# A change to a kernel

A Trainium2 kernel in raw Bass. Each change is traced through the code before it is run; then its result is given, and at the end why.

## The inputs

From the reference program:

~~~python
kernel_name = 'mk_conv_attn_hybrid_d2_conv_nhwc256_r2_506969'
~~~

The reference program's inputs, by name, type and shape:

~~~text
x: float32 [8, 32, 25, 128]
L0_conv_W_in: float32 [512, 128]
L0_conv_conv_w: float32 [256, 4]
L0_conv_conv_b: float32 [256]
L0_conv_W_xproj: float32 [48, 256]
L0_conv_W_dt: float32 [256, 16]
L0_conv_b_dt: float32 [256]
L0_conv_A_log: float32 [256, 16]
L0_conv_D_skip: float32 [256]
L0_conv_W_out: float32 [128, 256]
L0_conv_ln_w: float32 [128]
L1_attn_W: float32 [128, 384]
L1_attn_proj_w: float32 [128, 128]
L1_attn_proj_b: float32 [128]
L1_ffn_Wr: float32 [128, 8]
L1_ffn_br: float32 [8]
L1_ffn_W1: float32 [8, 128, 256]
L1_ffn_b1: float32 [8, 256]
L1_ffn_W2: float32 [8, 256, 128]
L1_ffn_b2: float32 [8, 128]
L1_ffn_gamma: float32 [128]
L1_ffn_beta: float32 [128]
~~~

## The kernel

This version passes the check below. Parts that the changes do not touch are left out, as marked.

~~~python
import concourse.bass as bass
from concourse import mybir
from contextlib import ExitStack
class Signal:
    def __init__(self, sem, per_turn, primed=0):
        self.sem = sem
        self.per_turn = per_turn
        self.primed = primed
    def at(self, turn, k):
        return turn * self.per_turn + k + self.primed
class Order:
    def __init__(self, sem, per_turn):
        self.sem = sem
        self.per_turn = per_turn
        self.count = 0
    def after(self, engine, turn, ins):
        self.count += 1
        ins.then_inc(self.sem, 1)
        engine.wait_ge(self.sem, turn * self.per_turn + self.count)
def mamba_attention_moe(nc, x, w_in_t, conv_w, conv_b, w_xp_t, w_dt_t, b_dt, a_log, d_skip, w_out_t,
# ... lines 21 to 27 left out
    B, T, J, C = x.shape
    TOK = T * J
    P = 128
# ... lines 31 to 36 left out
    H = 8
    HD = C // H
    NE, _, F = w1.shape
    FC = F // P
    TOPK = 2
    TT = 100
    NT = TOK // TT
    HALF = TOK // 2
    ST = [(k * P, min(P, TOK - k * P)) for k in range((TOK + P - 1) // P)]
    NST = len(ST)
    BANK = 512
# ... lines 48 to 50 left out
    Q_PARTS = [0, 0, 1, 1, 0, 2]
    K_PARTS = [0, 1, 0, 1, 2, 0]
    KST = len(Q_PARTS) * HD
# ... lines 54 to 56 left out
    out_v = out.rearrange("n t j c -> n (t j) c").rearrange("n (k p) c -> n p k c", p=TT)
    ctx = ExitStack()
    with ctx:
        def sb(name, shape, dt=f32):
            return ctx.enter_context(nc.sbuf_tensor(name, shape, dt))
        def sem(name):
            return ctx.enter_context(nc.semaphore(name))
        def sig(name, per_turn=1):
            return Signal(sem(name), per_turn)
        freed = []
        def freeing(name, per_turn=1):
            freed.append(Signal(sem(name), per_turn, primed=1))
            return freed[-1]
# ... lines 70 to 82 left out
        w_r_sb = sb("w_r_sb", [P, NE])
        b_r_sb = sb("b_r_sb", [1, NE])
# ... lines 85 to 90 stand in the diff
        pick_c = sb("pick_c", [C_ROWS, NS, P], bf16)
        x_mean = sb("x_mean", [P, B])
        def by_chunk(name):
            return sb(name, [P, NC_, TOK])
        x_tok = sb("x_tok", [TT, NT, C])
# ... lines 96 to 101 left out
        xnT = sb("xnT", [P, TOK])
        conv_acc, z_act, xc, dt_sb, sp_e, sp_l = map(by_chunk, ("conv_acc", "z_act", "xc", "dt_sb", "sp_e", "sp_l"))
# ... lines 104 to 110 stand in the diff
        hst = sb("hst", [P, 2, TOK])
        g = sb("g", [P, 2, TOK])
        x_sum = sb("x_sum", [TT, NT, C])
        rms_v = sb("rms_v", [TT, 3, NT])
        def over(tile, size, rows=P, **dims):
            spec = " ".join(dims)
            return tile[0:rows, :, :].rearrange("p a b -> p (a b)")[:, 0:size].rearrange(f"p ({spec}) -> p {spec}", **dims)
        sq = over(sp_e, NT * C, rows=TT, k=NT, c=C)
        o_rms = over(z_act, NT * C, rows=TT, k=NT, c=C)
        def norm_tiles(name):
            return {k: sb(f"{name}_{k}", [TT, a, NT]) if k != "stats" else sb(f"{name}_{k}", [TT, NT, a])
                    for k, a in (("stats", 6), ("mv", 3), ("r", 2))}
# ... lines 123 to 142 stand in the diff
        oT = part_rest
        o_tok_v = o_tok[:, :, :, :].rearrange("p h i d -> p h (i d)")
# ... lines 145 to 157 stand in the diff
        top_w = sb("top_w", [B, 4])
        w_diag = sb("w_diag", [B, B, TOPK])
        w_all = sb("w_all", [P, B * TOPK])
        idx = sb("idx", [1, B * TOPK], u32)
        PS = ctx.enter_context(nc.psum_tensor("PS", [P, 8 * BANK], f32))
        def bank(b, cols=BANK):
            return PS[:, b * BANK:b * BANK + cols]
        def wide(b):
            return PS[:, b * BANK:b * BANK + TOK]
        def halves(b):
            return PS[:, b * BANK:(b + 2) * BANK].rearrange("p (a t) -> p a t", a=2)[:, :, 0:HALF]
# ... lines 169 to 175 stand in the diff
        fT_dram = nc.dram_tensor("fT_dram", (B, P, TOK), f32).ap()
        top_dram = nc.dram_tensor("top_dram", (B, TOPK), u32).ap()
# ... lines 178 to 203 left out
        sp_ln = sig("sp_ln")
        dt_ready = sig("dt_ready")
# ... lines 206 to 212 stand in the diff
        cb_up = sig("cb_up", NSTEP)
        g_ready = sig("g_ready", NSTEP)
        y_up = sig("y_up", NSTEP)
# ... lines 216 to 232 left out
        NSTK = 2 * len(Q_PARTS)
        stacks_in = sig("stacks_in", 16 * NSTK)
# ... lines 235 to 249 stand in the diff
        oT_up = sig("oT_up")
        oT_ready = sig("oT_ready")
        proj_up = sig("proj_up")
        t2_ready = freeing("t2_ready")
# ... lines 254 to 266 left out
        top_ready = sem("top_ready")
        top_moved = sem("top_moved")
# ... lines 269 to 300 stand in the diff
            return acc, kt, q, 4 * (acc // 2) + q, (acc % 2) * HALF
        NW = [0]
        @block.sync
        def _(sp):
            def load(dst, src):
                NW[0] += 16
                sp.dma_start(dst, src).then_inc(weights_in, 16)
# ... lines 308 to 328 left out
            def turn(n, m):
# ... lines 330 to 340 left out
                if n is not None:
# ... lines 342 to 345 left out
                    sp.dma_start(fT_dram[bass.ds(n, 1)].rearrange("o p f -> (o p) f"), fT[:, :]).then_inc(f_out.sem, 16)
# ... lines 347 to 349 left out
            turn(B - 1, None)
            sp.wait_ge(top_ready, 1)
            sp.dma_start(top_dram, top_i[:, 0:TOPK]).then_inc(top_moved, 16)
            sp.wait_ge(top_moved, 16)
# ... lines 354 to 376 stand in the diff
            nc.gpsimd.memset(w_dt_sb[:, :], 0.0).then_inc(weights_set, 1)
            nc.gpsimd.memset(ones[:, :], 1.0)
            nc.gpsimd.memset(neg_half[:, :], -0.5)
            pool_order.after(pool, 0, nc.gpsimd.memset(ident[:, :], 0.0))
# ... lines 381 to 390 left out
            def rsqrt(out_, in_):
                return nc.gpsimd.tensor_tensor(out_, in_, neg_half[0:in_.shape[0], 0:in_.shape[1]], ALU.pow)
            def turn(n, m):
                if m is not None:
# ... lines 395 to 404 left out
                    rsqrt(rms_v[:, 2, :], rms_v[:, 1, :]).then_inc(rms_ready.sem, 1)
                if n is not None:
                    pool.wait_ge(ln2_var.sem, ln2_var.at(n, 1))
                    rsqrt(norm2["r"][:, 1, :], norm2["r"][:, 0, :]).then_inc(ln2_std.sem, 1)
                if m is not None:
                    pool.wait_ge(ln1_var.sem, ln1_var.at(m, 1))
                    rsqrt(norm1["r"][:, 1, :], norm1["r"][:, 0, :]).then_inc(ln1_std.sem, 1)
            turn(None, 0)
# ... lines 413 to 430 stand in the diff
            act_order.after(act, 0, nc.scalar.activation(a_sb[:, :, :], a_sb[:, :, :], ACT.Exp))
            nc.scalar.mul(a_sb[:, :, :], a_sb[:, :, :], -1.0).then_inc(a_exp, 1)
# ... lines 433 to 437 left out
            def turn(n, m):
# ... lines 439 to 458 left out
                if m is not None:
# ... lines 460 to 473 left out
                    nc.scalar.activation(sp_l[:, :, :], sp_e[:, :, :], ACT.Ln, bias=1.0).then_inc(sp_ln.sem, 1)
                    act.wait_ge(dt_ready.sem, dt_ready.at(m, 1))
                for i in range(NSTEP):
                    if m is not None:
                        ck, s = divmod(i, NS)
                        if i >= 2:
                            act.wait_ge(scan_done.sem, scan_done.at(m, i - 1))
                        nc.scalar.activation(dA[:, i % 2, :].rearrange("p (j t) -> p j t", t=T)[:, :, 1:T],
# ... lines 482 to 499 stand in the diff
                    act.wait_ge(out_up.sem, out_up.at(m, 1))
                    nc.scalar.activation(sq[:, :, :], tokens(2), ACT.Square).then_inc(rms_sq.sem, 1)
                if n is not None:
                    act.wait_ge(oT_up.sem, oT_up.at(n, 1))
                    nc.scalar.copy(oT[:, :].rearrange("p (a t) -> p a t", a=2), halves(4)).then_inc(oT_ready.sem, 1)
# ... lines 505 to 507 left out
                if m is not None:
                    act.wait_ge(ln1T_up.sem, ln1T_up.at(m, 1))
                    nc.scalar.copy(lnT[:, :].rearrange("p (a t) -> p a t", a=2), halves(0)).then_inc(ln1T_ready.sem, 1)
# ... lines 511 to 513 left out
            turn(B - 1, None)
            for i in range(3):
# ... lines 516 to 542 stand in the diff
                dve_order_rt.after(dve, 0, nc.vector.tensor_tensor(
                    pick_c[:, :, :], pick_c[:, :, :],
                    ident[0:C_ROWS, 32 * q:32 * q + NS].unsqueeze(2).to_broadcast([C_ROWS, NS, P]), ALU.add))
            nc.vector.memset(w_diag[:, :, :], 0.0).then_inc(consts_dve, 1)
            dve.wait_ge(weights_in, NW[0])
            def norm_stats(then, tiles, src, eps):
                stats, mv, r = tiles["stats"], tiles["mv"], tiles["r"]
                for k in range(NT):
                    last = nc.vector.bn_stats(stats[:, k, :], src[:, k, :])
                then(last)
                even_m, even_m2, odd_m, odd_m2 = (stats[:, :, c] for c in (1, 2, 4, 5))
                nc.vector.tensor_tensor(mv[:, 0, :], even_m, odd_m, ALU.add)
                nc.vector.tensor_tensor(mv[:, 1, :], even_m, odd_m, ALU.subtract)
                then(nc.vector.tensor_tensor(mv[:, 2, :], even_m2, odd_m2, ALU.add))
                nc.vector.tensor_scalar(mv[:, 0, :], mv[:, 0, :], 0.5, None, ALU.mult)
                nc.vector.scalar_tensor_tensor(mv[:, 1, :], mv[:, 1, :], 0.25, mv[:, 1, :], ALU.mult, ALU.mult)
                then(nc.vector.tensor_scalar(mv[:, 2, :], mv[:, 2, :], 1.0 / C, eps, ALU.mult, ALU.add))
                return nc.vector.tensor_tensor(r[:, 0, :], mv[:, 2, :], mv[:, 1, :], ALU.add)
            def norm_apply(tiles, src, dst):
                for k in range(NT):
                    last = nc.vector.tensor_scalar(dst[:, k, :], src[:, k, :], tiles["mv"][:, 0, k:k + 1],
                                                   tiles["r"][:, 1, k:k + 1], ALU.subtract, ALU.mult)
                return last
            def turn(n, m):
# ... lines 567 to 570 left out
                def athen(ins):
                    dve_order_a.after(dve, n, ins)
# ... lines 573 to 598 left out
                if m is not None:
# ... lines 600 to 602 left out
                    for ck in range(NC_):
# ... lines 604 to 607 left out
                        for back in range(1, TAPS):
                            ins = nc.vector.scalar_tensor_tensor(
# ... lines 610 to 635 left out
                for i in range(NSTEP):
                    if m is not None:
# ... lines 638 to 646 left out
                        nc.vector.tensor_tensor(g[:, i % 2, :], hst[:, i % 2, :], wide(2), ALU.mult).then_inc(g_ready.sem, 1)
                    if n is not None:
                        for j in max_share(i):
                            kt, h = divmod(j, H)
                            rows = ST[kt][1]
# ... lines 652 to 667 stand in the diff
                        dve.wait_ge(y_up.sem, y_up.at(m, i + 1))
                        mthen(nc.vector.scalar_tensor_tensor(xc[:, ck, :], xc[:, ck, :], d_skip_sb[:, ck:ck + 1], wide(0),
                                                             ALU.mult, ALU.add))
                        nc.vector.tensor_tensor(conv_acc[:, ck, :].rearrange("p (t j) -> p j t", j=J),
                                                xc[:, ck, :].rearrange("p (j t) -> p j t", j=J),
# ... lines 673 to 679 stand in the diff
                    mthen(nc.vector.reduce_sum(rms_v[:, 0, :], sq[:, :, :], X))
                    nc.vector.tensor_scalar(rms_v[:, 1, :], rms_v[:, 0, :], 1.0 / C, 1e-6, ALU.mult, ALU.add).then_inc(ms_ready.sem, 1)
                if n is not None:
                    dve.wait_ge(oTok_up.sem, oTok_up.at(n, 1))
                    for b in range(4):
                        src = PS[0:TT, (4 + b) * BANK:(5 + b) * BANK].rearrange("p (k d) -> p k d", d=32)
                        last = nc.vector.reciprocal(o_rec[:, 16 * b:16 * (b + 1)], src[:, :, HD])
                    athen(last)
                    for b in range(4):
                        src = PS[0:TT, (4 + b) * BANK:(5 + b) * BANK].rearrange("p (k d) -> p k d", d=32)
                        rec = o_rec[:, 16 * b:16 * (b + 1)].unsqueeze(2).to_broadcast([TT, 16, HD])
                        last = nc.vector.tensor_tensor(o_tok[:, :, 2 * b:2 * b + 2, :].rearrange("p h i d -> p i h d"),
# ... lines 692 to 754 left out
            for k in range(TOPK):
                last = nc.vector.tensor_scalar(w_diag[:, :, k], ident[0:B, 0:B], top_w[:, 2 + k:3 + k], None, ALU.mult)
            last.then_inc(w_diag_ready, 1)
# ... lines 758 to 785 stand in the diff
            pe.wait_ge(consts_pool, 1)
            pe.wait_ge(consts_dve, 1)
            pe.wait_ge(weights_in, NW[0])
            def channel_major(src, b):
                for k in range(NT):
                    a, o = divmod(k * TT, HALF)
                    last = nc.tensor.transpose(PS[:, (b + a) * BANK + o:(b + a) * BANK + o + TT], src[:, k, :], ident[0:TT, 0:TT])
                return last
            def over_spans(b, lhsT, rhs, start=True, stop=True):
                for at, width in SPANS:
                    last = nc.tensor.matmul(PS[:, b * BANK + at:b * BANK + at + width], lhsT, rhs[:, at:at + width],
                                            start=start, stop=stop)
                return last
            def turn(n, m):
# ... lines 800 to 805 left out
                def max_scores(j):
                    kt, h = divmod(j, H)
                    at, rows = ST[kt]
# ... lines 809 to 811 left out
                    if j >= 2:
                        pe.wait_ge(smax_read.sem, smax_read.at(n, j - 1))
                    b = 4 + 2 * (j % 2)
                    for o, width in SPANS:
# ... lines 816 to 834 stand in the diff
                                     q_stack[:, h, q0:q0 + HALF], start=True, stop=True).then_inc(s_up.sem, 1)
                if n is not None:
                    pe.wait_ge(ln1T_ready.sem, ln1T_ready.at(n, 1))
                    pe.wait_ge(mean_read.sem, mean_read.at(n, 0))
                    over_spans(4, w_qkv_sb[:, 0:C], lnT).then_inc(q_up.sem, 1)
                    over_spans(6, w_qkv_sb[:, C:2 * C], lnT).then_inc(k_up.sem, 1)
# ... lines 841 to 854 left out
                if m is not None:
# ... lines 856 to 867 left out
                    for at, width in SPANS:
                        for ck in range(NC_):
                            last = nc.tensor.matmul(PS[:, at:at + width], w_xp_sb[:, ck, :],
# ... lines 871 to 878 left out
                for i in range(NSTEP):
                    if m is not None:
                        if i >= 1:
                            pe.wait_ge(g_ready.sem, g_ready.at(m, i))
                        over_spans(2, pick_c[:, i % NS, :], c_parts).then_inc(cb_up.sem, 1)
                        if i >= 1:
                            sum_states(i - 1)
# ... lines 886 to 904 stand in the diff
                    pe.wait_ge(o_copied.sem, o_copied.at(n, 4))
                    for k in range(NT):
                        for gr in range(2):
                            o = 4 * BANK + k * 2 * P + gr * P
                            last = nc.tensor.transpose(PS[0:TT, o:o + P], o_raw[:, gr, k:TOK:NT], ident[:, :])
                    last.then_inc(oTok_up.sem, 1)
                if m is not None:
                    pe.wait_ge(y_ready.sem, y_ready.at(m, NC_))
                    for k in range(NT):
                        for ck in range(NC_):
                            last = nc.tensor.matmul(PS[0:TT, 2 * BANK + k * C:2 * BANK + (k + 1) * C], conv_acc[:, ck, k * TT:(k + 1) * TT],
                                                    w_out_sb[:, ck, :], start=(ck == 0), stop=(ck == NC_ - 1))
                    last.then_inc(out_up.sem, 1)
                if n is not None:
# ... lines 919 to 928 left out
                    for k in range(NT):
                        last = nc.tensor.matmul(bank(6, 1), f_tok[:, k, :], ones[0:TT, 0:1], start=(k == 0), stop=(k == NT - 1))
# ... lines 931 to 938 left out
            pe.wait_ge(mean_read.sem, mean_read.at(B, 0))
            nc.tensor.matmul(PS[0:B, 0:NE], x_mean[:, :], w_r_sb[:, :], start=True, stop=False)
            nc.tensor.matmul(PS[0:B, 0:NE], ones[0:1, 0:B], b_r_sb[:, :], start=False, stop=True).then_inc(logits_up, 1)
            pe.wait_ge(routed, 1)
            nc.tensor.matmul(PS[0:B, BANK:BANK + NE], ones[0:B, 0:B], rt[:, 3, :], start=True, stop=True).then_inc(loads_up, 1)
            pe.wait_ge(w_diag_ready, 1)
# ... lines 945 to 967 stand in the diff
          'L1_ffn_gamma', 'L1_ffn_beta']
_TRANSPOSED = ('L0_conv_W_in', 'L0_conv_W_xproj', 'L0_conv_W_dt', 'L0_conv_W_out')
_BY_PARTITION = ('L0_conv_conv_b', 'L0_conv_b_dt', 'L0_conv_D_skip', 'L1_ffn_b1')
def kernel(**inputs):
# ... lines 972 to 977 left out
    for name in _NAMES:
# ... lines 979 to 985 left out
        args.append(nc.dram_tensor(f"in_{name}", a.shape, _mybir.dt.from_np(a.dtype), kind="ExternalInput").ap())
# ... lines 987 to 991 left out
~~~

## The check

Each version is built for the chip and then run in the instruction-level simulator with its race detector on. The run must end, and the outputs must be finite and agree with the reference within bounds. A version can fail by a data race, a semaphore race, a deadlock, NaN or inf, wrong values, a read of memory that it has not written, or a refusal by the build. The simulator fills memory that was never written with NaN and refuses most reads of bytes that still belong to an earlier tile.

## Change 1, to the kernel above

~~~diff
--- before.py
+++ after.py
@@ -85,6 +85,7 @@
         gamma_sb = sb("gamma_sb", [TT, C])
         beta_sb = sb("beta_sb", [TT, C])
         ident = sb("ident", [P, P])
+        ident_bf = sb("ident_bf", [P, P], bf16)
         group_avg = sb("group_avg", [P, P])
         ones = sb("ones", [P, P])
         neg_half = sb("neg_half", [P, NT])
@@ -104,7 +105,7 @@
         xd = sb("xd", [P, TOK])
         c_mid = sb("c_mid", [C_ROWS, TOK], bf16)
         c_parts = sb("c_parts", [C_ROWS, TOK], bf16)
-        NBB = 4
+        NBB = 3
         b_all = sb("b_all", [P, NBB, TOK])
         dbu = sb("dbu", [P, 2, TOK])
         dA = sb("dA", [P, 2, TOK])
@@ -123,20 +124,21 @@
         norm1 = norm_tiles("norm1")
         norm2 = norm_tiles("norm2")
         t1 = sb("t1", [TT, NT, C])
-        ln1_tok = sb("ln1_tok", [TT, NT, C])
+        ln1_tok = over(sp_l, NT * C, rows=TT, k=NT, c=C)
         lnT = sb("lnT", [P, TOK])
         q_part = sb("q_part", [P, 3, TOK], bf16)
         k_part = sb("k_part", [P, 3, TOK], bf16)
         part_rest = sb("part_rest", [P, TOK])
         c_rest = part_rest[0:C_ROWS, :]
         v_ext = sb("v_ext", [P, NST, H, 32])
-        NPROB = 4
+        NPROB = 8
         probs = sb("probs", [P, NPROB, HALF])
         q_stack = sb("q_stack", [KST + 3, H, TOK], bf16)
         k_stack = sb("k_stack", [KST + 3, H, TOK], bf16)
         q_max = sb("q_max", [P, NST, H])
-        m_row = sb("m_row", [H, TOK])
-        m_part = sb("m_part", [H, 3, TOK], bf16)
+        q_max_rest = sb("q_max_rest", [P, NST, H])
+        q_max_parts = sb("q_max_parts", [P, NST, H, 3], bf16)
+        m_rows = sb("m_rows", [H * 3, TOK], bf16)
         o_raw = sb("o_raw", [P, 2, TOK])
         o_rec = sb("o_rec", [TT, NT * H])
         o_tok = sb("o_tok", [TT, H, NT, HD])
@@ -145,13 +147,21 @@
         t2 = sb("t2", [TT, NT, C])
         f_tok = sb("f_tok", [TT, NT, C])
         fT = sb("fT", [P, TOK])
-        w1_e = over(conv_acc, TOPK * F, k=TOPK, f=F)
-        w2_e = over(dt_sb, TOPK * F, k=TOPK, a=FC, c=C)
-        w2_s = over(xc, TOPK * F, k=TOPK, a=FC, c=C)
-        hidden = [over(t, 2 * TOK, a=2, t=TOK)[:, i, :] for t in (sp_e, sp_l) for i in range(2)]
-        b1_e = sb("b1_e", [P, TOPK, FC])
-        b2_e = sb("b2_e", [1, TOPK, C])
-        b2_s = sb("b2_s", [1, C])
+        def pair(tile, size, rows=P, **dims):
+            both = over(tile, 2 * size, rows, z=2, **{"s": size})
+            spec = " ".join(dims)
+            return [both[:, z, :].rearrange(f"p ({spec}) -> p {spec}", **dims) for z in range(2)]
+        w1_e = pair(conv_acc, TOPK * F, k=TOPK, f=F)
+        w2_e = pair(dt_sb, TOPK * F, k=TOPK, a=FC, c=C)
+        w2_s = pair(xc, TOPK * F, k=TOPK, a=FC, c=C)
+        fT_e = [dbu[:, z, :] for z in range(2)]
+        hidden = [[t[:, i, :] for t in tiles for i in range(2)] for tiles in ((dA, hst), (g, sp_e))]
+        f_e = pair(probs, NT * C, rows=TT, k=NT, c=C)
+        t2_e = pair(b_all, NT * C, rows=TT, k=NT, c=C)
+        fin_e = [x_tok, x_sum]
+        b1_e = [sb(f"b1_e{z}", [P, TOPK, FC]) for z in range(2)]
+        b2_e = [sb(f"b2_e{z}", [1, TOPK, C]) for z in range(2)]
+        b2_s = [sb(f"b2_s{z}", [1, C]) for z in range(2)]
         rt = sb("rt", [NE, 16, NE])
         top_v = sb("top_v", [B, 8])
         top_i = sb("top_i", [B, 8], u32)
@@ -169,7 +179,6 @@
         def tokens(b):
             return PS[0:TT, b * BANK:(b + 2) * BANK].rearrange("p (k c) -> p k c", c=C)
         parts_dram = nc.dram_tensor("parts_dram", (2, P, 3, TOK), bf16).ap()
-        max_dram = nc.dram_tensor("max_dram", (H, 3, TOK), bf16).ap()
         b_dram = nc.dram_tensor("b_dram", (NS, TOK), f32).ap()
         t2_dram = nc.dram_tensor("t2_dram", (B, TT, NT * C), f32).ap()
         f_dram = nc.dram_tensor("f_dram", (B, TT, NT * C), f32).ap()
@@ -206,7 +215,7 @@
         u_ready = sig("u_ready")
         c_ready = sig("c_ready")
         NSTEP = NC_ * NS
-        b_in = [sig(f"b_in{k}", 16 * NSTEP // NBB) for k in range(NBB)]
+        b_in = [sig(f"b_in{k}", 16 * len(range(k, NSTEP, NBB))) for k in range(NBB)]
         dbu_ready = sig("dbu_ready", NSTEP)
         dA_ready = sig("dA_ready", NSTEP)
         scan_done = sig("scan_done", NSTEP)
@@ -235,15 +244,15 @@
         NMAX = NST * H
         smax_up = sig("smax_up", NMAX)
         smax_read = sig("smax_read", NMAX)
+        max_split = sig("max_split")
         maxT_up = sig("maxT_up")
-        m_parts = sig("m_parts")
-        max_out = sig("max_out", 16)
-        max_in = sig("max_in", 16 * 3)
+        m_rows_ready = sig("m_rows_ready")
+        max_in = sig("max_in", 16 * H)
         NUNIT = 2 * 2 * NST * 4
         PER_ACC = NST * 4
         s_up = sig("s_up", NUNIT)
         probs_ready = sig("probs_ready", NUNIT)
-        pv_up = sig("pv_up", NUNIT)
+        pv_up = sig("pv_up", NUNIT // 4)
         o_copied = sig("o_copied", 4)
         oTok_up = sig("oTok_up")
         o_tok_ready = sig("o_tok_ready")
@@ -269,32 +278,39 @@
         w_diag_ready = sem("w_diag_ready")
         w_all_up = sem("w_all_up")
         w_all_ready = sem("w_all_ready")
-        e_w1_in = sig("e_w1_in", 16 * (2 * TOPK + 1))
-        e_w2_in = sig("e_w2_in", 16 * 2 * TOPK)
-        e_res_in = sig("e_res_in", 16 * 2)
-        e_w2_scaled = freeing("e_w2_scaled")
-        h_up = sig("h_up", TOPK * FC)
-        h_ready = freeing("h_ready", TOPK * FC)
-        y_e_up = freeing("y_e_up")
-        res_read = freeing("res_read")
-        lnf_var = sig("lnf_var")
-        lnf_std = sig("lnf_std")
-        lnf_ready = sig("lnf_ready")
-        fin_ready = freeing("fin_ready")
-        out_stored = freeing("out_stored", 16)
+        def sigs(name, per_turn=1):
+            return [sig(f"{name}{z}", per_turn) for z in range(2)]
+        def freeings(name, per_turn=1):
+            return [freeing(f"{name}{z}", per_turn) for z in range(2)]
+        e_w1_in = sigs("e_w1_in", 16 * (2 * TOPK + 1))
+        e_w2_in = sigs("e_w2_in", 16 * 2 * TOPK)
+        e_res_in = sigs("e_res_in", 16 * 2)
+        e_w2_scaled = freeings("e_w2_scaled")
+        h_up = sigs("h_up", TOPK * FC)
+        h_ready = freeings("h_ready", TOPK * FC)
+        y_e_up = freeings("y_e_up")
+        res_read = freeings("res_read")
+        lnf_var = sigs("lnf_var")
+        lnf_std = sigs("lnf_std")
+        lnf_ready = sigs("lnf_ready")
+        gamma_read = freeings("gamma_read")
+        fin_ready = freeings("fin_ready")
+        out_stored = freeings("out_stored", 16)
         dve_order_m = Order(sem("dve_order_m"), 26)
-        dve_order_a = Order(sem("dve_order_a"), 12)
+        dve_order_a = Order(sem("dve_order_a"), 11)
         dve_order_rt = Order(sem("dve_order_rt"), 0)
-        dve_order_e = Order(sem("dve_order_e"), 5)
+        dve_order_e = Order(sem("dve_order_e"), 10)
         act_order = Order(sem("act_order"), 0)
         pool_order = Order(sem("pool_order"), 0)
         pool_order_e = Order(sem("pool_order_e"), 2)
         block = ctx.enter_context(nc.Block())
+        MAX_STEPS = 12
+        UNIT_FROM = MAX_STEPS + 2
         def max_share(i):
-            return range(i * 2 * NMAX // NSTEP, min((i + 1) * 2 * NMAX // NSTEP, NMAX))
+            return range(i * NMAX // MAX_STEPS, (i + 1) * NMAX // MAX_STEPS) if i < MAX_STEPS else range(0)
         def unit_share(i):
-            j = i - NSTEP // 2
-            return range(j * 2 * NUNIT // NSTEP, (j + 1) * 2 * NUNIT // NSTEP) if j >= 0 else range(0)
+            j, steps = i - UNIT_FROM, NSTEP - UNIT_FROM
+            return range(j * NUNIT // steps, (j + 1) * NUNIT // steps) if j >= 0 else range(0)
         def unit(i):
             acc, rest = divmod(i, PER_ACC)
             kt, q = divmod(rest, 4)
@@ -354,23 +370,24 @@
             sp.dma_start(idx[:, :], top_dram.rearrange("(o b) k -> o (b k)", o=1)).then_inc(top_moved, 16)
             sp.wait_ge(top_moved, 32)
             sp.wait_ge(f_out.sem, f_out.at(B, 0))
-            with nc.sync.Fori(0, B) as n:
-                sp.wait_ge(h_ready.sem, h_ready.at(n, 0))
-                sp.dma_start(fT[:, :], fT_dram[bass.ds(n, 1)].rearrange("o p f -> (o p) f")).then_inc(e_w1_in.sem, 16)
-                experts = []
-                for k in range(TOPK):
-                    e = nc.sync.value_load(idx[0:1, bass.ds(n * TOPK + k, 1)], min_val=0, max_val=NE - 1)
-                    experts.append(e)
-                    sp.dma_start(w1_e[:, k, :], w1[bass.ds(e, 1)].rearrange("o d f -> (o d) f")).then_inc(e_w1_in.sem, 16)
-                    sp.dma_start(b1_e[:, k, :], b1[bass.ds(e, 1)].rearrange("o p c -> (o p) c")).then_inc(e_w1_in.sem, 16)
-                sp.wait_ge(e_w2_scaled.sem, e_w2_scaled.at(n, 0))
-                for k, e in enumerate(experts):
-                    sp.dma_start(w2_e[:, k, :, :], w2[bass.ds(e, 1)].rearrange("o (c p) d -> (o p) c d", p=P)).then_inc(e_w2_in.sem, 16)
-                    sp.dma_start(b2_e[:, k, :], b2[bass.ds(e, 1)]).then_inc(e_w2_in.sem, 16)
-                sp.wait_ge(res_read.sem, res_read.at(n, 0))
-                sp.dma_start(f_tok[:, :, :].rearrange("p k c -> p (k c)"), f_dram[bass.ds(n, 1)].rearrange("o p f -> (o p) f")).then_inc(e_res_in.sem, 16)
-                sp.wait_ge(fin_ready.sem, fin_ready.at(n, 0))
-                sp.dma_start(t2[:, :, :].rearrange("p k c -> p (k c)"), t2_dram[bass.ds(n, 1)].rearrange("o p f -> (o p) f")).then_inc(e_res_in.sem, 16)
+            with nc.sync.Fori(0, B // 2) as n:
+                for z in range(2):
+                    bt = n * 2 + z
+                    sp.wait_ge(h_ready[z].sem, h_ready[z].at(n, 0))
+                    sp.dma_start(fT_e[z], fT_dram[bass.ds(bt, 1)].rearrange("o p f -> (o p) f")).then_inc(e_w1_in[z].sem, 16)
+                    experts = []
+                    for k in range(TOPK):
+                        e = nc.sync.value_load(idx[0:1, bass.ds(bt * TOPK + k, 1)], min_val=0, max_val=NE - 1)
+                        experts.append(e)
+                        sp.dma_start(w1_e[z][:, k, :], w1[bass.ds(e, 1)].rearrange("o d f -> (o d) f")).then_inc(e_w1_in[z].sem, 16)
+                        sp.dma_start(b1_e[z][:, k, :], b1[bass.ds(e, 1)].rearrange("o p c -> (o p) c")).then_inc(e_w1_in[z].sem, 16)
+                    sp.wait_ge(e_w2_scaled[z].sem, e_w2_scaled[z].at(n, 0))
+                    for k, e in enumerate(experts):
+                        sp.dma_start(w2_e[z][:, k, :, :], w2[bass.ds(e, 1)].rearrange("o (c p) d -> (o p) c d", p=P)).then_inc(e_w2_in[z].sem, 16)
+                        sp.dma_start(b2_e[z][:, k, :], b2[bass.ds(e, 1)]).then_inc(e_w2_in[z].sem, 16)
+                    sp.wait_ge(fin_ready[z].sem, fin_ready[z].at(n, 0))
+                    sp.dma_start(f_e[z].rearrange("p k c -> p (k c)"), f_dram[bass.ds(bt, 1)].rearrange("o p f -> (o p) f")).then_inc(e_res_in[z].sem, 16)
+                    sp.dma_start(t2_e[z].rearrange("p k c -> p (k c)"), t2_dram[bass.ds(bt, 1)].rearrange("o p f -> (o p) f")).then_inc(e_res_in[z].sem, 16)
         @block.gpsimd
         def _(pool):
             nc.gpsimd.memset(w_xp_sb[:, :, :], 0.0)
@@ -413,18 +430,21 @@
             with nc.gpsimd.Fori(0, B - 1) as n:
                 turn(n, n + 1)
             turn(B - 1, None)
-            with nc.gpsimd.Fori(0, B) as n:
-                pool.wait_ge(lnf_var.sem, lnf_var.at(n, 1))
-                rsqrt(norm1["r"][:, 1, :], norm1["r"][:, 0, :]).then_inc(lnf_std.sem, 1)
-                pool.wait_ge(lnf_ready.sem, lnf_ready.at(n, 1))
-                pool.wait_ge(out_stored.sem, out_stored.at(n, 0))
+            with nc.gpsimd.Fori(0, B // 2) as n:
                 pool_order_e.count = 0
-                pool_order_e.after(pool, n, nc.gpsimd.tensor_tensor(
-                    o_rms[:, :, :], ln1_tok[:, :, :], gamma_sb[:, :].unsqueeze(1).to_broadcast([TT, NT, C]), ALU.mult))
-                pool_order_e.after(pool, n, nc.gpsimd.tensor_tensor(
-                    o_rms[:, :, :], o_rms[:, :, :], beta_sb[:, :].unsqueeze(1).to_broadcast([TT, NT, C]), ALU.add))
-                pool.wait_ge(e_res_in.sem, e_res_in.at(n, 32))
-                nc.gpsimd.tensor_tensor(o_rms[:, :, :], o_rms[:, :, :], t2[:, :, :], ALU.add).then_inc(fin_ready.sem, 1)
+                for z in range(2):
+                    pool.wait_ge(lnf_var[z].sem, lnf_var[z].at(n, 1))
+                    rsqrt(norm1["r"][:, 1, :], norm1["r"][:, 0, :]).then_inc(lnf_std[z].sem, 1)
+                    fin = fin_e[z][:, :, :]
+                    pool.wait_ge(lnf_ready[z].sem, lnf_ready[z].at(n, 1))
+                    pool.wait_ge(out_stored[z].sem, out_stored[z].at(n, 0))
+                    nc.gpsimd.tensor_tensor(fin, ln1_tok, gamma_sb[:, :].unsqueeze(1).to_broadcast([TT, NT, C]),
+                                            ALU.mult).then_inc(gamma_read[z].sem, 1)
+                    pool.wait_ge(gamma_read[z].sem, gamma_read[z].at(n, 1))
+                    pool_order_e.after(pool, n, nc.gpsimd.tensor_tensor(
+                        fin, fin, beta_sb[:, :].unsqueeze(1).to_broadcast([TT, NT, C]), ALU.add))
+                    pool.wait_ge(e_res_in[z].sem, e_res_in[z].at(n, 32))
+                    nc.gpsimd.tensor_tensor(fin, fin, t2_e[z], ALU.add).then_inc(fin_ready[z].sem, 1)
         @block.scalar
         def _(act):
             act.wait_ge(weights_in, NW[0])
@@ -482,18 +502,17 @@
                                              dt_sb[:, ck, :].rearrange("p (j t) -> p j t", t=T)[:, :, 1:T],
                                              ACT.Exp, scale=a_sb[:, ck, s:s + 1]).then_inc(dA_ready.sem, 1)
                     if n is not None:
-                        if i == NSTEP // 2 - 1:
-                            act.wait_ge(m_parts.sem, m_parts.at(n, 1))
-                            act.dma_start(max_dram, m_part[:, :, :]).then_inc(max_out.sem, 16)
-                            act.wait_ge(max_out.sem, max_out.at(n, 16))
-                            for a in range(3):
-                                act.dma_start(q_stack[KST + a:KST + a + 1, :, :],
-                                              max_dram[:, a, :].rearrange("(o h) t -> o h t", o=1)).then_inc(max_in.sem, 16)
+                        if i == MAX_STEPS:
+                            act.wait_ge(maxT_up.sem, maxT_up.at(n, 1))
+                            nc.scalar.copy(m_rows[:, :], PS[0:3 * H, 4 * BANK:4 * BANK + TOK]).then_inc(m_rows_ready.sem, 1)
+                            act.wait_ge(m_rows_ready.sem, m_rows_ready.at(n, 1))
+                            for h in range(H):
+                                act.dma_start(q_stack[KST:KST + 3, h, :], m_rows[3 * h:3 * (h + 1), :]).then_inc(max_in.sem, 16)
                         for j in unit_share(i):
                             rows = ST[unit(j)[1]][1]
                             act.wait_ge(s_up.sem, s_up.at(n, j + 1))
-                            if j >= NPROB:
-                                act.wait_ge(pv_up.sem, pv_up.at(n, j - NPROB + 1))
+                            if j >= NPROB and j % 4 == 0:
+                                act.wait_ge(pv_up.sem, pv_up.at(n, (j - NPROB) // 4 + 1))
                             nc.scalar.activation(probs[0:rows, j % NPROB, :], bank(4 + j % 2, HALF)[0:rows], ACT.Exp,
                                                  scale=ATT_SCALE).then_inc(probs_ready.sem, 1)
                 if m is not None:
@@ -516,27 +535,34 @@
                 act.wait_ge(rt_ready, i + 1)
                 src, dst = [(rt[:, 1, :], rt[:, 2, :]), (rt[:, 5, :], rt[:, 6, :]), (top_w[:, 0:1], top_w[:, 1:2])][i]
                 nc.scalar.activation(dst, src, ACT.Exp).then_inc(rt_exp, 1)
-            with nc.scalar.Fori(0, B) as n:
-                act.wait_ge(e_w1_in.sem, e_w1_in.at(n, e_w1_in.per_turn))
-                act.wait_ge(y_e_up.sem, y_e_up.at(n, 0))
-                for i in range(TOPK * FC):
-                    k, fc = divmod(i, FC)
-                    act.wait_ge(h_up.sem, h_up.at(n, i + 1))
-                    nc.scalar.activation(hidden[i], wide(2 * (i % 2)), ACT.Gelu, bias=b1_e[:, k, fc:fc + 1]).then_inc(h_ready.sem, 1)
-                act.wait_ge(fin_ready.sem, fin_ready.at(n, 1))
-                act.dma_start(out_v[bass.ds(n, 1)].rearrange("o p k c -> (o p) k c"), o_rms[:, :, :]).then_inc(out_stored.sem, 16)
-            act.wait_ge(out_stored.sem, out_stored.at(B, 0))
+            with nc.scalar.Fori(0, B // 2) as n:
+                for z in range(2):
+                    act.wait_ge(e_w1_in[z].sem, e_w1_in[z].at(n, e_w1_in[z].per_turn))
+                    act.wait_ge(y_e_up[z].sem, y_e_up[z].at(n, 0))
+                    for i in range(TOPK * FC):
+                        k, fc = divmod(i, FC)
+                        act.wait_ge(h_up[z].sem, h_up[z].at(n, i + 1))
+                        nc.scalar.activation(hidden[z][i], wide(2 * (i % 2)), ACT.Gelu, bias=b1_e[z][:, k, fc:fc + 1]).then_inc(h_ready[z].sem, 1)
+                    if z == 1:
+                        act.wait_ge(fin_ready[0].sem, fin_ready[0].at(n, 1))
+                        act.dma_start(out_v[bass.ds(n * 2, 1)].rearrange("o p k c -> (o p) k c"), fin_e[0][:, :, :]).then_inc(out_stored[0].sem, 16)
+                act.wait_ge(fin_ready[1].sem, fin_ready[1].at(n, 1))
+                act.dma_start(out_v[bass.ds(n * 2 + 1, 1)].rearrange("o p k c -> (o p) k c"), fin_e[1][:, :, :]).then_inc(out_stored[1].sem, 16)
+            for z in range(2):
+                act.wait_ge(out_stored[z].sem, out_stored[z].at(B // 2, 0))
         @block.vector
         def _(dve):
             for signal in freed:
                 dve.sem_inc(signal.sem, 1)
             nc.vector.memset(dA[:, :, :], 0.0)
             nc.vector.memset(probs[:, :, :], 0.0)
+            nc.vector.memset(q_max[:, :, :], 0.0)
             nc.vector.memset(k_stack[KST:KST + 3, :, :], 1.0)
             nc.vector.memset(v_ext[:, 0:NST - 1, :, :], 1.0)
             dve_order_rt.after(dve, 0, nc.vector.memset(v_ext[:, NST - 1, :, :], 0.0))
             nc.vector.memset(v_ext[0:ST[-1][1], NST - 1, :, :], 1.0)
             dve.wait_ge(consts_pool, 1)
+            nc.vector.tensor_copy(ident_bf[:, :], ident[:, :])
             dve_order_rt.after(dve, 0, nc.vector.tensor_copy(
                 pick_c[:, :, :], ident[0:C_ROWS, 0:NS].unsqueeze(2).to_broadcast([C_ROWS, NS, P])))
             for q in range(1, 3):
@@ -652,16 +678,16 @@
                             dve.wait_ge(smax_up.sem, smax_up.at(n, j + 1))
                             nc.vector.tensor_reduce(q_max[0:rows, kt, h:h + 1], wide(4 + 2 * (j % 2))[0:rows], axis=X,
                                                     op=ALU.max, negate=True).then_inc(smax_read.sem, 1)
-                        if i == NSTEP // 2 - 1:
-                            dve.wait_ge(maxT_up.sem, maxT_up.at(n, 1))
-                            athen(nc.vector.tensor_copy(m_row[:, :], PS[0:H, 4 * BANK:4 * BANK + TOK]))
-                            athen(nc.vector.tensor_copy(m_part[:, 0, :], m_row[:, :]))
-                            athen(nc.vector.tensor_tensor(m_row[:, :], m_row[:, :], m_part[:, 0, :], ALU.subtract))
-                            athen(nc.vector.tensor_copy(m_part[:, 1, :], m_row[:, :]))
-                            nc.vector.tensor_tensor(m_part[:, 2, :], m_row[:, :], m_part[:, 1, :], ALU.subtract).then_inc(m_parts.sem, 1)
+                        if i == MAX_STEPS - 1:
+                            dve.wait_ge(smax_read.sem, smax_read.at(n, NMAX))
+                            athen(nc.vector.tensor_copy(q_max_parts[:, :, :, 0], q_max[:, :, :]))
+                            athen(nc.vector.tensor_tensor(q_max_rest[:, :, :], q_max[:, :, :], q_max_parts[:, :, :, 0], ALU.subtract))
+                            athen(nc.vector.tensor_copy(q_max_parts[:, :, :, 1], q_max_rest[:, :, :]))
+                            nc.vector.tensor_tensor(q_max_parts[:, :, :, 2], q_max_rest[:, :, :], q_max_parts[:, :, :, 1],
+                                                    ALU.subtract).then_inc(max_split.sem, 1)
                         for acc in range(4):
-                            if i == min(NSTEP // 2 + (acc + 1) * NSTEP // 8, NSTEP - 1) and acc < 3:
-                                dve.wait_ge(pv_up.sem, pv_up.at(n, (acc + 1) * PER_ACC))
+                            if (acc + 1) * PER_ACC + 1 in unit_share(i - 1):
+                                dve.wait_ge(pv_up.sem, pv_up.at(n, (acc + 1) * PER_ACC // 4))
                                 nc.vector.tensor_copy(o_raw[:, acc // 2, (acc % 2) * HALF:(acc % 2 + 1) * HALF],
                                                       bank(6 + acc % 2, HALF)).then_inc(o_copied.sem, 1)
                     if m is not None and s == NS - 1:
@@ -673,7 +699,7 @@
                                                 z_act[:, ck, :].rearrange("p (j t) -> p j t", j=J),
                                                 ALU.mult).then_inc(y_ready.sem, 1)
                 if n is not None:
-                    dve.wait_ge(pv_up.sem, pv_up.at(n, 4 * PER_ACC))
+                    dve.wait_ge(pv_up.sem, pv_up.at(n, PER_ACC))
                     nc.vector.tensor_copy(o_raw[:, 1, HALF:TOK], bank(7, HALF)).then_inc(o_copied.sem, 1)
                 if m is not None:
                     dve.wait_ge(rms_sq.sem, rms_sq.at(m, 1))
@@ -758,28 +784,30 @@
             dve.wait_ge(w_all_up, 1)
             nc.vector.tensor_copy(w_all[:, :], bank(2, B * TOPK)).then_inc(w_all_ready, 1)
             dve.wait_ge(w_all_ready, 1)
-            with nc.vector.Fori(0, B) as n:
+            with nc.vector.Fori(0, B // 2) as n:
                 dve_order_e.count = 0
                 def ethen(ins):
                     dve_order_e.after(dve, n, ins)
-                dve.wait_ge(e_w2_in.sem, e_w2_in.at(n, e_w2_in.per_turn))
-                dve.wait_ge(y_e_up.sem, y_e_up.at(n, 0))
-                ethen(nc.vector.tensor_scalar(b2_s[:, :], b2_e[:, 0, :], w_all[0:1, bass.ds(n * TOPK, 1)], None, ALU.mult))
-                ethen(nc.vector.scalar_tensor_tensor(b2_s[:, :], b2_e[:, 1, :], w_all[0:1, bass.ds(n * TOPK + 1, 1)], b2_s[:, :],
-                                                     ALU.mult, ALU.add))
-                for k in range(TOPK):
-                    last = nc.vector.tensor_scalar(w2_s[:, k, :, :], w2_e[:, k, :, :], w_all[:, bass.ds(n * TOPK + k, 1)],
-                                                   None, ALU.mult)
-                last.then_inc(e_w2_scaled.sem, 1)
-                dve.wait_ge(e_res_in.sem, e_res_in.at(n, 32))
-                dve.wait_ge(y_e_up.sem, y_e_up.at(n, 1))
-                nc.vector.tensor_tensor(t1[:, :, :], f_tok[:, :, :], tokens(4), ALU.add).then_inc(res_read.sem, 1)
-                dve.wait_ge(res_read.sem, res_read.at(n, 1))
-                norm_stats(ethen, norm1, t1, 1e-5).then_inc(lnf_var.sem, 1)
-                dve.wait_ge(lnf_std.sem, lnf_std.at(n, 1))
-                dve.wait_ge(fin_ready.sem, fin_ready.at(n, 0))
-                norm_apply(norm1, t1, ln1_tok).then_inc(lnf_ready.sem, 1)
-                dve.wait_ge(lnf_ready.sem, lnf_ready.at(n, 1))
+                for z in range(2):
+                    weight = [bass.ds(n * 2 * TOPK + z * TOPK + k, 1) for k in range(TOPK)]
+                    dve.wait_ge(e_w2_in[z].sem, e_w2_in[z].at(n, e_w2_in[z].per_turn))
+                    dve.wait_ge(y_e_up[z].sem, y_e_up[z].at(n, 0))
+                    ethen(nc.vector.tensor_scalar(b2_s[z][:, :], b2_e[z][:, 0, :], w_all[0:1, weight[0]], None, ALU.mult))
+                    ethen(nc.vector.scalar_tensor_tensor(b2_s[z][:, :], b2_e[z][:, 1, :], w_all[0:1, weight[1]], b2_s[z][:, :],
+                                                         ALU.mult, ALU.add))
+                    for k in range(TOPK):
+                        last = nc.vector.tensor_scalar(w2_s[z][:, k, :, :], w2_e[z][:, k, :, :], w_all[:, weight[k]],
+                                                       None, ALU.mult)
+                    last.then_inc(e_w2_scaled[z].sem, 1)
+                    dve.wait_ge(e_res_in[z].sem, e_res_in[z].at(n, 32))
+                    dve.wait_ge(y_e_up[z].sem, y_e_up[z].at(n, 1))
+                    nc.vector.tensor_tensor(t1[:, :, :], f_e[z], tokens(4 + 2 * z), ALU.add).then_inc(res_read[z].sem, 1)
+                    dve.wait_ge(res_read[z].sem, res_read[z].at(n, 1))
+                    norm_stats(ethen, norm1, t1, 1e-5).then_inc(lnf_var[z].sem, 1)
+                    dve.wait_ge(lnf_std[z].sem, lnf_std[z].at(n, 1))
+                    dve.wait_ge(gamma_read[1 - z].sem, gamma_read[1 - z].at(n, z))
+                    norm_apply(norm1, t1, ln1_tok).then_inc(lnf_ready[z].sem, 1)
+                    dve.wait_ge(lnf_ready[z].sem, lnf_ready[z].at(n, 1))
             assert dve_order_e.count == dve_order_e.per_turn, dve_order_e.count
         @block.tensor
         def _(pe):
@@ -816,19 +844,22 @@
                         last = nc.tensor.matmul(PS[0:rows, b * BANK + o:b * BANK + o + width], q_stack[0:KST, h, at:at + rows],
                                                 k_stack[0:KST, h, o:o + width], start=True, stop=True)
                     last.then_inc(smax_up.sem, 1)
-                def times_v(j):
-                    acc, kt, q, h, _ = unit(j)
-                    pe.wait_ge(probs_ready.sem, probs_ready.at(n, j + 1))
-                    if acc >= 2 and j % PER_ACC == 0:
-                        pe.wait_ge(o_copied.sem, o_copied.at(n, acc - 1))
-                    nc.tensor.matmul(PS[32 * q:32 * (q + 1), (6 + acc % 2) * BANK:(6 + acc % 2) * BANK + HALF],
-                                     v_ext[:, kt, h, :], probs[:, j % NPROB, :],
-                                     start=(kt == 0), stop=(kt == NST - 1)).then_inc(pv_up.sem, 1)
+                def four_times_v(group):
+                    for j in range(4 * group, 4 * group + 4):
+                        acc, kt, q, h, _ = unit(j)
+                        if q == 0:
+                            pe.wait_ge(probs_ready.sem, probs_ready.at(n, j + 4))
+                            if acc >= 2 and kt == 0:
+                                pe.wait_ge(o_copied.sem, o_copied.at(n, acc - 1))
+                        last = nc.tensor.matmul(PS[32 * q:32 * (q + 1), (6 + acc % 2) * BANK:(6 + acc % 2) * BANK + HALF],
+                                                v_ext[:, kt, h, :], probs[:, j % NPROB, :],
+                                                start=(kt == 0), stop=(kt == NST - 1))
+                    last.then_inc(pv_up.sem, 1)
                 def scores(j):
                     _, kt, _, h, q0 = unit(j)
                     at, rows = ST[kt]
                     if j == 0:
-                        pe.wait_ge(max_in.sem, max_in.at(n, 16 * 3))
+                        pe.wait_ge(max_in.sem, max_in.at(n, 16 * H))
                     if j >= 2:
                         pe.wait_ge(probs_ready.sem, probs_ready.at(n, j - 1))
                     nc.tensor.matmul(bank(4 + j % 2, HALF)[0:rows], k_stack[:, h, at:at + rows],
@@ -886,19 +917,19 @@
                     if n is not None:
                         for j in max_share(i):
                             max_scores(j)
-                        if i == NSTEP // 2 - 1:
-                            pe.wait_ge(smax_read.sem, smax_read.at(n, NMAX))
+                        if i == MAX_STEPS:
+                            pe.wait_ge(max_split.sem, max_split.at(n, 1))
                             for k, (at, rows) in enumerate(ST):
-                                last = nc.tensor.transpose(PS[0:H, 4 * BANK + at:4 * BANK + at + rows], q_max[0:rows, k, :],
-                                                           ident[0:rows, 0:rows])
+                                last = nc.tensor.matmul(PS[0:3 * H, 4 * BANK + at:4 * BANK + at + rows],
+                                                        q_max_parts[0:rows, k, :, :].rearrange("p h a -> p (h a)"),
+                                                        ident_bf[0:rows, 0:rows], start=True, stop=True)
                             last.then_inc(maxT_up.sem, 1)
                         for j in unit_share(i):
                             scores(j)
-                            if j >= 2:
-                                times_v(j - 2)
-                if n is not None:
-                    times_v(NUNIT - 2)
-                    times_v(NUNIT - 1)
+                            if j % 4 == 1 and j >= 4:
+                                four_times_v(j // 4 - 1)
+                if n is not None:
+                    four_times_v(NUNIT // 4 - 1)
                 if m is not None:
                     sum_states(NSTEP - 1)
                 if n is not None:
@@ -945,23 +976,24 @@
             nc.tensor.matmul(bank(2, B * TOPK), ones[0:B, :], w_diag[:, :, :].rearrange("p b k -> p (b k)"),
                              start=True, stop=True).then_inc(w_all_up, 1)
             pe.wait_ge(w_all_ready, 1)
-            with nc.tensor.Fori(0, B) as n:
-                pe.wait_ge(e_w1_in.sem, e_w1_in.at(n, e_w1_in.per_turn))
-                for i in range(TOPK * FC):
-                    k, fc = divmod(i, FC)
-                    if i >= 2:
-                        pe.wait_ge(h_ready.sem, h_ready.at(n, i - 1))
-                    over_spans(2 * (i % 2), w1_e[:, k, fc * P:(fc + 1) * P], fT).then_inc(h_up.sem, 1)
-                pe.wait_ge(h_ready.sem, h_ready.at(n, TOPK * FC))
-                pe.wait_ge(e_w2_scaled.sem, e_w2_scaled.at(n, 1))
-                pe.wait_ge(res_read.sem, res_read.at(n, 0))
-                for kt in range(NT):
-                    o = 4 * BANK + kt * C
+            with nc.tensor.Fori(0, B // 2) as n:
+                for z in range(2):
+                    pe.wait_ge(e_w1_in[z].sem, e_w1_in[z].at(n, e_w1_in[z].per_turn))
                     for i in range(TOPK * FC):
-                        nc.tensor.matmul(PS[0:TT, o:o + C], hidden[i][:, kt * TT:(kt + 1) * TT], w2_s[:, i // FC, i % FC, :],
-                                         start=(i == 0), stop=False)
-                    last = nc.tensor.matmul(PS[0:TT, o:o + C], ones[0:1, 0:TT], b2_s[:, :], start=False, stop=True)
-                last.then_inc(y_e_up.sem, 1)
+                        k, fc = divmod(i, FC)
+                        if i >= 2:
+                            pe.wait_ge(h_ready[z].sem, h_ready[z].at(n, i - 1))
+                        over_spans(2 * (i % 2), w1_e[z][:, k, fc * P:(fc + 1) * P], fT_e[z]).then_inc(h_up[z].sem, 1)
+                    pe.wait_ge(h_ready[z].sem, h_ready[z].at(n, TOPK * FC))
+                    pe.wait_ge(e_w2_scaled[z].sem, e_w2_scaled[z].at(n, 1))
+                    pe.wait_ge(res_read[z].sem, res_read[z].at(n, 0))
+                    for kt in range(NT):
+                        o = (4 + 2 * z) * BANK + kt * C
+                        for i in range(TOPK * FC):
+                            nc.tensor.matmul(PS[0:TT, o:o + C], hidden[z][i][:, kt * TT:(kt + 1) * TT], w2_s[z][:, i // FC, i % FC, :],
+                                             start=(i == 0), stop=False)
+                        last = nc.tensor.matmul(PS[0:TT, o:o + C], ones[0:1, 0:TT], b2_s[z][:, :], start=False, stop=True)
+                    last.then_inc(y_e_up[z].sem, 1)
 _NAMES = ['x', 'L0_conv_W_in', 'L0_conv_conv_w', 'L0_conv_conv_b', 'L0_conv_W_xproj', 'L0_conv_W_dt', 'L0_conv_b_dt',
           'L0_conv_A_log', 'L0_conv_D_skip', 'L0_conv_W_out', 'L0_conv_ln_w', 'L1_attn_W', 'L1_attn_proj_w',
           'L1_attn_proj_b', 'L1_ffn_Wr', 'L1_ffn_br', 'L1_ffn_W1', 'L1_ffn_b1', 'L1_ffn_W2', 'L1_ffn_b2',
~~~

### Trace

**Step 1. Hunks in order.**
- `ident_bf` is added. `NBB` goes 4 to 3, with `b_all` and `b_in` following.
- `ln1_tok` becomes an overlay on `sp_l`. `NPROB` goes 4 to 8. `m_row`, `m_part` and `max_dram` go; `q_max_rest`, `q_max_parts` and `m_rows` come.
- Expert buffers become pairs laid over `conv_acc`, `dt_sb`, `xc`, `dbu`, `dA`, `hst`, `g`, `sp_e`, `probs`, `b_all`, `x_tok` and `x_sum`.
- Semaphores: `max_split`, `m_rows_ready`, a `max_in` of 16*H, `pv_up` per four units, expert signals doubled, `gamma_read` new.
- Shares: 12 steps of maxima, units from step 14.
- Each engine's expert loop runs `B // 2` trips with `z` in 0, 1.
- The row maximum is split before the transpose, which becomes a bf16 matmul.

**Step 2. Sizes.** `tokens` spans 1024 columns and `o_rec` takes 4*16 of `NT * H`, with H=8, so NT=8, TOK=800, C=128, HD=16, KST=96, HALF=400, NST=7 (last tile 32 rows), NMAX=56, NUNIT=112, PER_ACC=28. The old `hidden` had four entries, so TOPK*FC=4 and F=256. NC_=2 and NS=16 fit, giving NSTEP=32. Per partition, added: 256+6400+224+336+1600+16+1024+512 = 10368 bytes. Removed: 3200+4096+3200+4800 = 15296. The total shrinks.

**Step 3. Do the overlays fit?** `pair` needs 2*512=1024 of 1600 elements in `conv_acc`, `dt_sb` and `xc`; 2048 of 3200 in `probs`; 2048 of 2400 in `b_all`. `ln1_tok` takes 1024 of 1600. `hidden[1]` uses `g` and `sp_e`, not `sp_l`, so it does not meet `ln1_tok`. The z halves are disjoint.

**Step 4. `ln1_tok` on `sp_l` inside the turns.** Could the Ln activation of turn m+1 overwrite it too early? ScalarE runs `act.wait_ge(ln1T_up.sem, ln1T_up.at(m, 1))` at the end of turn m, so the transposes have read it. In the other direction, the `sp_l` readers feed `dt_ready` and `dbu_ready`, which precede the scans and hence norm 1. Whether anything else in turn n reads `ln1_tok`, as a residual say, is in left-out lines.

**Step 5. `NBB = 3`.** `range(k, 32, 3)` has 11, 11 and 10 entries, so `b_in` per turn is 176, 176, 160: exact where the old division would not be. The waits indexed by `NBB` are left out. Across turns, slot 0 was last used by step 30; a load of turn m+1 reads `b_dram`, which comes from that turn's projection. The exact guard is not printed.

**Step 6. Maxima.** `max_share(i)` is `range(i*56//12, (i+1)*56//12)`: step 0 gives 0..3, step 6 gives 28..31, step 11 gives 51..55. All 56 are covered. At step 11 VectorE waits `smax_read` 56, then reads all of `q_max`; rows 32..127 of tile 6 come from the new `memset(q_max)`. Three `athen` calls replace four, and `dve_order_a` goes 12 to 11: they agree.

**Step 7. The matmul transpose.** TensorE at step 12 waits `max_split`, after every reduction of banks 4-7. Its operands are `[rows, 24]` and `[rows, rows]`, both bf16, with output `PS[0:24, 2048+at...]`. At `at`=384 the output ends at column 512 and the next begins bank 5, so none crosses. Multiplying by 1.0 keeps each bf16 part exact, and the copy to bf16 `m_rows` loses nothing. `start=True` clears bits, not data, by the PSUM page of the Trainium skill, so neighbouring columns survive. `ident_bf` is written before `consts_dve` is raised, and VectorE waits `consts_pool` first.

**Step 8. The rows into `q_stack`.** Row 3h+a holds head h part a; eight DMAs move `[3, 800]` to partitions 96..98, adding 128 = 16*H, which `scores(0)` awaits in full. The DMA page of the Trainium skill gives meaning only to the full count, and that is what is awaited. ScalarE waits `m_rows_ready` before issuing. `m_rows` is rewritten a turn later, after `s_up` waits that follow `max_in`. Score writes to bank 4 also follow this copy.

**Step 9. Does step 12 lock up?** ScalarE stops on `maxT_up` after issuing dA 12; TensorE needs VectorE step 11, which needs dA 11 only. It frees itself.

**Step 10. Units.** Group g is issued after `scores(4g+5)`: j=5 gives group 0, j=57 gives 13, j=109 gives 26, and the tail gives 27, so 28 increments match `NUNIT // 4`. ScalarE at j=8 waits for one group, which read slots 0..3; at j=12, for two. Units 9..11 use slots already released at j=8. Group 0 needs `probs_ready` 4, due before score 5 is consumed. One increment on the last of four matmuls is sound, since the TensorE page says matmuls complete in program order.

**Step 11. Output copies.** With 18 steps, 29 lies in share 24..30 (step 18), so VectorE copies at step 19 on `pv_up` 7. Unit 57 lies in step 23, copy at 24 on 14. Unit 85 lies in step 27, copy at 28 on 21. Group 14, issued at j=61 in step 23, needs the first copy; group 21, j=89 in step 28, needs the second. Both were made in earlier VectorE steps. The final wait of 28 matches.

**Step 12. Expert loads.** `e_w1_in` gets five DMAs (80), `e_w2_in` four (64), `e_res_in` two (32), each per z. `h_ready[z].at(n, 0)` frees `w1_e`, `fT_e` and `b1_e`; `e_w2_scaled` frees `w2_e`; `fin_ready` frees both `f_e` (read before `lnf_var`) and `t2_e`. On the first trip Sync follows `top_moved`, raised after VectorE's routing, hence after the turns' readers. `B // 2` needs an even B, and x's shape gives B=8.

**Step 13. Expert PSUM.** z=1 begins banks 0-3 only after `h_ready[0]` reached four. Sums go to banks 4-5 and 6-7, each under its own `res_read`. VectorE reading 4-5 beside TensorE writing 6-7 touches other banks.

**Step 14. Shared `norm1`, `t1`, `ln1_tok`.** Could z=1 overwrite `ln1_tok` during the gamma product of z=0? `gamma_read[1 - z].at(n, z)` asks n+2 of `gamma_read[0]` for z=1, this turn's read, and n+1 of `gamma_read[1]` for z=0, last turn's. Pool's second rsqrt follows `lnf_var[1]`, after VectorE waited `lnf_ready[0]`. Ordered counts are 10 and 2, as declared.

**Step 15. Stores.** ScalarE stores z=0 after the z=1 Gelus; `fin_ready[0]` needs none of those. GpSimd awaits `out_stored[z]` of the previous trip, so no cycle forms.

**Step 16. Weighing.** No printed line yields a fault. The riskiest new access is `ln1_tok` shared by both halves and laid over `sp_l`: the `gamma_read` wait closes the expert loop and `ln1T_up` closes the turns. Remaining doubt lies in left-out users of `NBB` and `ln1_tok`. The forecast is a pass.

Verdict before the run: it passes the check (chance of passing: 82 in 100).

### Result

The version passed the check.

## Why change 1 passed

A near version failed with a semaphore race:

~~~text
SemaphoreRace: Pool (I-599) waits for semaphore $130 b_in0 >= 186, which can be met part-way through SP (I-161) (incremented it to 192): on hardware the wait may pass before all of it has landed.
~~~

From that version to this one:

~~~diff
--- before.py
+++ after.py
@@ -216,5 +216,5 @@
         c_ready = sig("c_ready")
         NSTEP = NC_ * NS
-        b_in = [sig(f"b_in{k}", 16 * NSTEP // NBB) for k in range(NBB)]
+        b_in = [sig(f"b_in{k}", 16 * len(range(k, NSTEP, NBB))) for k in range(NBB)]
         dbu_ready = sig("dbu_ready", NSTEP)
         dA_ready = sig("dA_ready", NSTEP)
@@ -860,5 +860,5 @@
                     at, rows = ST[kt]
                     if j == 0:
-                        pe.wait_ge(max_in.sem, max_in.at(n, 16 * 3))
+                        pe.wait_ge(max_in.sem, max_in.at(n, 16 * H))
                     if j >= 2:
                         pe.wait_ge(probs_ready.sem, probs_ready.at(n, j - 1))
~~~

The easiest break was the ring `b_all` going from four slots to three. `NSTEP` is 32, and 3 does not divide it: slots 0 and 1 get 11 loads per turn, slot 2 gets 10. The line that keeps this right is `b_in = [sig(f"b_in{k}", 16 * len(range(k, NSTEP, NBB))) ...]`, giving 176, 176 and 160.

The near version kept `16 * NSTEP // NBB`, which is 170 for every slot. Slot 0 really holds 176 after one turn, so the next turn's first wait became 170 + 16 = 186, while the load it meant raises the count to 192. That is the message: Pool waits for `b_in0 >= 186`, met part-way through the increment to 192. With 176 the wait is 192 exactly. The rule comes from the message and from the Trainium skill's DMA page: only the full 16 of each load means its data has landed.

The near version also left `max_in.at(n, 16 * 3)` beside eight DMAs that add 128. A wait for 48 could pass with rows still missing; the message does not report it, and no run with that fault alone is shown. `16 * H` asks for all 128.

On a chip. No chip run of this version is shown, and a pass in the simulator leaves that open.

The trace in hindsight. Step 5 decided it: it counted 11, 11 and 10 loads, gave 176, 176, 160, and said the old division would not be exact, which the near run confirms with its 186 against 192. Step 8 closed the second place, 128 = 16 * H awaited in full.

Step 2's NC_=2 and NS=16 were inferred; the message's numbers agree with `NSTEP` of 32, since 16 * 32 // 3 + 16 = 186. Left-out lines carried the `NBB` waits (step 5) and the `sp_l` readers (step 4). The pass settles these for the checker.

To carry over. When a DMA ring's slot count changes, count each slot's loads per turn separately if the slots no longer divide the steps; when a transfer is split into a different number of DMAs, recompute the awaited total as well as the per-turn constant.
